# A change to a kernel

A Trainium2 kernel in raw Bass. Each change is traced through the code before it is run; then its result is given, and at the end why.

## The inputs

The reference program's inputs, by name, type and shape:

~~~text
L0_attn_x: float32 [16, 512, 128]
L0_attn_Wq: float32 [128, 128]
L0_attn_bq: float32 [128]
L0_attn_Wk: float32 [128, 128]
L0_attn_bk: float32 [128]
L0_attn_Wv: float32 [128, 128]
L0_attn_bv: float32 [128]
L0_attn_Wo: float32 [128, 128]
L0_attn_bo: float32 [128]
L0_attn_phase: float32 [16, 3]
L0_attn_threshold: float32 []
L0_attn_temperature: float32 []
L0_ffn_weight: float32 [128, 128]
L0_ffn_bias: float32 [128]
~~~

## The kernel

This version passes the check below. Parts that the changes do not touch are left out, as marked.

~~~python
import math
from contextlib import ExitStack
import numpy as np
import concourse.bass as bass
from concourse import mybir
ALU = mybir.AluOpType
ACT = mybir.ActivationFunctionType
AX = mybir.AxisListType
F32 = mybir.dt.float32
BF16 = mybir.dt.bfloat16
F8 = mybir.dt.float8e4
NH, HD = 16, 8
B, L, H = 16, 512, 128
T = L // 128
# ... lines 15 to 17 left out
NQ, QB = 4, 4
QT_ = QB * T
STEPS = 2 * QB
TICKS = NH * STEPS
BY_DRAM = NQ - 1
FIRST_TURNED = NH * BY_DRAM
GROUPS = ((0, 3), (3, 5), (5, 6))
TERMS = len(GROUPS) * 2
PART_ROWS = 2 * HD
QK_ROWS = TERMS * PART_ROWS
ALL_ROWS = QK_ROWS + 2
K_COL = (0, 0, 1, 2)
K_COLS = 3
# ... lines 31 to 36 stand in the diff
Q_SCALE = HD ** -0.5 / LOG_WEIGHT
LIFT, MAX_BOUND = 200.0, 200.0
LEAST_SUM = 1e-36
FP6_MAX = 7.5
F8_SHIFT = 2.0 ** 6
WHOLE = 1.5 * 2.0 ** 23
TWO_PI = 2.0 * math.pi
PI_A, PI_B = 6.28125, 0.0019350051879882812
PI_C = TWO_PI - PI_A - PI_B
K_STAT, K_NEWTON, K_QUANT = 2 * T + 1, 3, 9
N_CONSTS = 10
STAGE = {0: 8, 1: 14, 2: 15, 3: 12, 4: 0, 5: 1, 6: 2, 7: 3, 8: 9, 9: 4, 10: 5, 11: 6, 12: 7, 13: 10, 14: 11, 15: 13}
# ... lines 49 to 57 stand in the diff
             to_grid_ve=17, from_grid_ve=19, turn_pe=(22, 24, 28, 32), xd_copy_act=(22, 24, 28, 32),
             ffn_pe=(24, 27, 31, 35), add_ve=(25, 28, 32, 36), stats1_ve=(27, 29, 33, 37), lnexp1_act=(31, 39),
             rstd1_ve=(33, 41), norm_ve=(41, 57, 73, 89))
LATE = ((dict(stats_ve=(50, 52), lnexp_act=54, rstd_ve=60, centre_ve=64, reduce_ve=66, scales_ve=68, to_grid_ve=72,
              from_grid_ve=74, turn_pe=(82, 90), xd_copy_act=(82, 90), ffn_pe=(84, 92), add_ve=(85, 93),
              stats1_ve=(88, 96), lnexp1_act=98, rstd1_ve=99),
         dict(stats_ve=(82, 83), lnexp_act=87, rstd_ve=91, centre_ve=97, reduce_ve=98, scales_ve=101, to_grid_ve=104,
              from_grid_ve=106, turn_pe=(110, 118), xd_copy_act=(110, 118), ffn_pe=(112, 120), add_ve=(113, 121),
              stats1_ve=(114, 122), lnexp1_act=124, rstd1_ve=125)),
        (dict(stats_ve=(1, 2), lnexp_act=4, rstd_ve=10, centre_ve=32, reduce_ve=33, scales_ve=34, to_grid_ve=40,
              from_grid_ve=41, turn_pe=(57, 81), xd_copy_act=(57, 81), ffn_pe=(60, 84), add_ve=(61, 85),
              stats1_ve=(62, 86), lnexp1_act=88, rstd1_ve=89),
# ... lines 70 to 84 left out
def macaron_kernel(nc, x, Wq, bq, Wk, bk, Wv, bv, Wo, bo, phase, threshold, temperature,
                   w_ffn, b_ffn, pos, out):
    with ExitStack() as ctx:
# ... lines 88 to 95 left out
        PART = sb("PART", [128, 8192], BF16)
# ... lines 97 to 99 left out
        OTS = sb("OTS", [128, L], F32)
# ... lines 101 to 130 left out
        def big(at, size):
            return BIG[:, at:at + size]
        E = big(0, 16384).rearrange("p (s j k l) -> p s j k l", s=2, j=QB, k=T)
        LNM = big(16384, 4096).rearrange("p (s k l) -> p s k l", s=2, k=T)
        AT = big(20480, 4096).rearrange("p (s j t n) -> p s j t n", s=2, j=QB, t=T)
        X = [X0[:, :, :, :], big(24576, 2048).rearrange("p (j t n) -> p j t n", j=QB, t=T),
             big(26624, 2048).rearrange("p (j t n) -> p j t n", j=QB, t=T), X3[:, :, :, :]]
        KT = big(28672, 2048).bitcast(BF16).rearrange("p (s c l) -> p s c l", s=2, c=4)
        QT = big(30720, 2048).bitcast(BF16).rearrange("p (s c l) -> p s c l", s=2, c=4)
        ROWS, INV = (big(20480 + 2048 * i, 2048).rearrange("p (j l) -> p j l", j=QB) for i in range(2))
        SUMS = big(22528, 2 * QB * NH * L // 128).rearrange("p (i x) -> p i x", i=2)
        def stage(h):
            return big(2048 * STAGE[h], 2048)
        XNT = PART[:, 0:1024].bitcast(F32)
        QF = PART[:, 1024:2048].bitcast(F32)
        KF = PART[:, 2048:3072].bitcast(F32)
        QPN = PART[:, 3072:6144].rearrange("p (a s l) -> p a s l", a=3, s=2)
        KP = PART[:, 6144:7680].rearrange("p (a l) -> p a l", a=3)
        XNTS = [XNT, OTS[:, :]]
# ... lines 150 to 158 stand in the diff
        QM = [PART[:, 4096:8192].rearrange("p (h l) -> p h l", l=L),
              VX[:, 1].rearrange("p j t h d -> p (j t h d)")[:, 0:2048].bitcast(BF16)
              .rearrange("p (h l) -> p h l", l=L)]
        BOUND4 = Q8[1][:, :, :, :].rearrange("p j t n -> p (j t n)").bitcast(F32)[:, 0:QB * NH * T]\
            .rearrange("p (j h t) -> p j h t", j=QB, h=NH)
        CB4 = OTS[0:NH * T, :].bitcast(BF16).rearrange("p (e j l) -> p e j l", e=2, j=QB)
        KROW4 = Q8[1][:, :, :, :].rearrange("p j t n -> p (j t n)").bitcast(F32)[:, QB * NH * T:QB * NH * T + QB * NH]\
            .rearrange("p (j h) -> p j h", j=QB)
        BROW4 = Q8[1][:, :, :, :].rearrange("p j t n -> p (j t n)").bitcast(BF16)[:, 640:640 + QB * NH * T]\
            .rearrange("p (j h t) -> p j h t", j=QB, h=NH)
        room = big(20480, 4096)
        TA = room[:, 0:8 * LC].rearrange("p (i l) -> p i l", l=LC)
# ... lines 171 to 179 left out
        Q_D = nc.dram_tensor("q_parts", [2, 128, 3, 2, QB, L], BF16).ap()
        K_D = nc.dram_tensor("k_parts", [2, 128, 3, 2, K_COLS, L], BF16).ap()
        O_D = nc.dram_tensor("head_rows", [2, NH, 128 // QB, QB, L], F32).ap()
        INV_D = nc.dram_tensor("inverse_sums", [NH, QB, L], F32).ap()
        SHIFT_D = nc.dram_tensor("shift_rows", [2, 2, QB, NH, L], BF16).ap()
        S_PS = ps("S_PS", [128, 2, 2, L])
        O_PS = ps("O_PS", [128, L])
        P_PS = ps("P_PS", [128, L])
        R_PS = ps("R_PS", [128, L])
        F_PS = ps("F_PS", [128, L])
        s = {}
        for n in """angles_in consts_in zero_set zeros_out ones_set con_set o_zero ident_made vx_ones
# ... lines 192 to 198 stand in the diff
                at_turned at_copied y_psum xa_bo x_after xb_biased out_sent
                top_turned flag_found flag_ready rows_zeroed
                max_scores max_found max_parts max_turned max_row max_in""".split():
            s[n] = ctx.enter_context(nc.semaphore(n))
        for n, k in [("x_in", 4), ("trig_in", 2), ("trig_more", 2), ("stats", 3), ("lnexp", 3), ("rstd", 3), ("quant", 2), ("xd_turned", 2),
                     ("xd_copied", 2), ("ffn_psum", 2), ("ffn_added", 2), ("stack_in", 2), ("lnm_in", 2)]:
            for i in range(k):
                s[f"{n}{i}"] = ctx.enter_context(nc.semaphore(f"{n}{i}"))
        for g in GROUP_SIZE:
            s[f"lnm_out_{g}"] = ctx.enter_context(nc.semaphore(f"lnm_out_{g}"))
        def past(count):
            return count > 0
        def settle(ve):
            ve.memset(CON[:, 3:4], 0.0)
        class Count:
            def __init__(self, eng, name, before=0):
                self.eng, self.sem, self.n = eng, s[name], before
            def __call__(self, ins, wait=True):
                ins.then_inc(self.sem, 1)
                self.n = self.n + 1
                if wait:
                    self.eng.wait_ge(self.sem, self.n)
        def head_of(m):
            return HEAD_ORDER[m % NH]
        def store_names(n):
            return ("first_out_q", "first_out_k") if n == 0 else ("parts_out_q", "parts_out_k")
        def stack_name(m):
            return "first_stack" if m == 0 else f"stack_in{m % 2}"
        def copied(t):
            return t % HALF_TILES >= FIRST_COPIED[t // HALF_TILES]
        def lnm_stored(engine, h):
            g = OUT_GROUP[h]
            engine.wait_ge(s[f"lnm_out_{g}"], 16 * GROUP_SIZE[g])
        def is_short(n):
            return n < NQ
        def x_of(n):
            return X[n] if is_short(n) else X[0]
        def slot_of(n):
            return n % 2 if is_short(n) else 0
        def at_of(n):
            return X[0] if n == BY_DRAM else AT[:, 0]
# ... lines 240 to 244 left out
        def calls_before(n, k):
            return sum(calls_of(i, k) for i in range(n))
# ... lines 247 to 266 left out
        def general_path(engine, body):
            engine.wait_ge(s["flag_ready"], 2)
            passed = engine.value_load(FLAG[0:1, 0:1], min_val=0, max_val=1)
            with engine.If(passed > 0):
                for n in range(NQ, 2 * NQ):
                    body(n)
        block = ctx.enter_context(nc.Block())
        def store_q(engine, n, j):
            ns = 2 if is_short(n) and j < QB - 1 else 1
            g = n * QB + j
            engine.wait_ge(s["q_hi"], g + 1)
            engine.wait_ge(s["q_mid"], g + 1)
            engine.wait_ge(s["q_lo"], g + 1)
            if ns == 2:
                engine.wait_ge(s["q_neg"], n * (QB - 1) + j + 1)
            engine.dma_start(Q_D[slot_of(n), :, :, j % 2, j:j + ns, :].rearrange("p a s l -> p a (s l)"),
                         qpn_of(n, j)[:, :, 0:ns, :].rearrange("p a s l -> p a (s l)")).then_inc(s[store_names(n)[0]], 16)
        def store_k(engine, n, j):
            g = n * QB + j
            engine.wait_ge(s["k_hi"], g + 1)
# ... lines 287 to 293 stand in the diff
            if m >= 2:
                engine.wait_ge(s["s_ready"], STEPS * (m - 1))
            if m % NH == 0 or m == 1:
                engine.wait_ge(s[store_names(n)[0]], 16 * QB * max(n, 1))
                engine.wait_ge(s[store_names(n)[1]], K_STORES * max(n, 1))
            head = slice(HD * h, HD * h + HD)
            for a, b in GROUPS:
                rows = slice(PART_ROWS * a, PART_ROWS * b)
                engine.dma_start(KT[rows, slot, 0:K_COLS, :].rearrange("p c l -> p (c l)"),
                                 K_D[slot_of(n), head, 3 - (b - a):3].rearrange("d a e c l -> d (a e) (c l)"))\
                      .then_inc(s[stack_name(m)], 16)
                engine.dma_start(QT[rows, slot, :, :].rearrange("p c l -> p (c l)"),
                                 Q_D[slot_of(n), head, 0:b - a].rearrange("d a e c l -> d (a e) (c l)"))\
                      .then_inc(s[stack_name(m)], 16)
        def load_shift(engine, m):
            n, h, slot = m // NH, head_of(m), m % 2
            if n == 0:
                engine.wait_ge(s["first_out_shift"], 16)
            elif m % NH == 0:
                engine.wait_ge(s["bound_out"], 16 * QB * n)
            engine.dma_start(QT[QK_ROWS:ALL_ROWS, slot, :, :], SHIFT_D[n % 2, :, :, h, :])\
                  .then_inc(s[stack_name(m)], 16)
        @block.sync
        def _(sp):
# ... lines 318 to 338 left out
            def store_mask(h):
                g = OUT_GROUP[h]
                sp.wait_ge(s["ln_mask"], MASK_ORDER.index(h) + 1)
                sp.dma_start(LNM_D[h], stage(h)).then_inc(s[f"lnm_out_{g}"], 16)
            def store_shift(n, j):
                g, ns = n * QB + j, 1 if j == QB - 1 else 2
                sp.wait_ge(s["bound_copied"], g - QB + 2)
                sp.dma_start(SHIFT_D[slot_of(n), j % 2, j:j + ns, :, :].rearrange("s h (t l) -> (h t) s l", t=T),
                             CB[:, 0:ns, :]).then_inc(s["bound_out"], 16)
            def load_mask(m):
                slot, h = m % 2, head_of(m)
                if is_short(m // NH):
                    sp.wait_ge(s["seeded"], T * (m - 1))
                    if m < NH:
                        lnm_stored(sp, h)
                        lnm_stored(sp, HEAD_ORDER[slot])
                sp.dma_start(LNM[:, slot, :, :].rearrange("p k l -> p (k l)"), LNM_D[h]).then_inc(s[f"lnm_in{slot}"], 16)
            def store_o(m):
                n, h = m // NH, head_of(m)
# ... lines 358 to 361 left out
            def load_sums(n):
# ... lines 363 to 366 left out
                else:
                    lnm_stored(sp, 13)
# ... lines 369 to 390 left out
            def head(m):
# ... lines 392 to 413 left out
                if m == 2:
                    store_mask(15)
                    sp.wait_ge(s["val_ready"], 2 * HALF_TILES)
                    load_x(3)
                if m == 3:
                    lnm_stored(sp, 15)
# ... lines 420 to 432 left out
            def general(n):
# ... lines 434 to 437 left out
                sp.wait_ge(s["parts_out_q"], 16 * QB * n)
                sp.wait_ge(s["parts_out_k"], K_STORES * n)
                for i in range(NH):
# ... lines 441 to 446 left out
                    sp.dma_start(QT[QK_ROWS:ALL_ROWS, slot, :, :].rearrange("p c l -> p (c l)"), CT[:, :])\
# ... lines 448 to 455 left out
            sp.dma_start(SHIFT_D[1, 1, 0, :, :], zeros[0:NH, :]).then_inc(s["zeros_out"], 16)
# ... lines 457 to 460 left out
            def load_functions(M, i, half, copy, name):
                for a, b in GROUPS:
# ... lines 463 to 469 left out
            load_functions(QM, 0, 1, 0, "trig_in")
            sp.wait_ge(s["trig_out_k"], 16)
            for half in range(2):
                for copy in range(1, COPIES):
                    load_functions(QM, 0, half, copy, "trig_more")
                    load_functions(KM, 1, half, copy, "trig_more")
            for h in MASK_ORDER[0:7]:
                store_mask(h)
            lnm_stored(sp, 3)
            load_x(1)
            store_mask(0)
            for h in range(9, 13):
# ... lines 482 to 488 stand in the diff
            for j in range(QB):
                store(NQ - 1, j)
            sp.wait_ge(s["out_sent"], 16 * B)
            sp.wait_ge(s["flag_ready"], 2)
            with sp.If(sp.value_load(FLAG[0:1, 0:1], min_val=0, max_val=1) > 0):
                for e, j in ((1, 2), (0, 1), (0, 3)):
                    sp.dma_start(Q_D[0, :, :, e, j, :], Q_D[1, :, :, 1, 0, :])\
                      .then_inc(s["rows_zeroed"], 16)
                sp.wait_ge(s["rows_zeroed"], 16 * 3)
            general_path(sp, general)
            sp.wait_ge(s["flag_ready"], 2)
# ... lines 500 to 502 left out
        def _(pool):
# ... lines 504 to 517 left out
                add_bias(x_of(n)[:, j, :, :], BO, "xa_bo")
            def bias_after(n, js=range(QB)):
                calls = calls_of(n, 2)
                for j in js:
                    pool.wait_ge(s["quant1"], (calls_before(n, 2) + j * calls // QB) * K_QUANT + 1)
                    add_bias(x_of(n)[:, j, :, :], BFH, "xb_biased")
            def square(n, j, q):
                g = n * QB + j
                pool.wait_ge(s[f"{q}_f"], g + 1)
                pool.wait_ge(s["ffn_psum0"], (n + 1) * QB)
                pool.wait_ge(s["norms_q"], g)
                F_, i = (QF, 0) if q == "q" else (KF, 1)
# ... lines 530 to 536 stand in the diff
                    pool.wait_ge(s[f"{q}_sq"], g + 1)
# ... lines 538 to 544 stand in the diff
            def chain(n, j):
                if is_short(n) and n:
                    square(n, j, "q")
                residue(n, j, "q")
                if is_short(n) and n:
                    square(n, j, "k")
                lo_part(n, j, "q")
                residue(n, j, "k")
                lo_part(n, j, "k")
            def general(n):
                bias_before(n)
                for j in range(QB):
# ... lines 557 to 562 left out
            pool.wait_ge(s["val_ready"], HALF_TILES)
            lnm_stored(pool, 1)
            pool.wait_ge(s["xa_biased"], QB)
            pool.memset(KT[QK_ROWS:ALL_ROWS, :, :, :], 1.0).then_inc(s["ones_set"], 1)
            pool.wait_ge(s["ones_set"], 1)
            for j in range(QB):
                residue(0, j, "q")
                lo_part(0, j, "q")
                residue(0, j, "k")
                store_q(pool, 0, j)
                lo_part(0, j, "k")
                store_k(pool, 0, j)
# ... lines 575 to 580 stand in the diff
            pool.memset(VX[:, 1, :, :, :, HD:HD + 1], 1.0).then_inc(s["vx_ones"], 1)
            def batch(n, j):
                chain(n, j)
                start_after(n, j)
            bias_before(1)
            batch(1, 0)
            batch(1, 1)
            bias_before(2, range(0, 2))
            batch(1, 2)
            batch(1, 3)
            bias_before(2, range(2, 4))
            batch(2, 0)
# ... lines 593 to 609 left out
        def _(act):
# ... lines 611 to 623 left out
            def xd_copy0(n, j):
                act.wait_ge(s["xd_turned0"], n * QB + j + 1)
                if n in (2, 3):
# ... lines 627 to 630 left out
                    if j == 2:
                        act.wait_ge(s["norms_q"], n * QB)
                elif j >= 2:
                    act.wait_ge(s["ffn_psum0"], n * QB + j - 1)
                elif j == 0 and is_short(n):
                    act.wait_ge(s["norms_q"], n * QB)
                elif j == 1 and not is_short(n):
# ... lines 638 to 645 left out
            def full_part(n, j, q):
                g = n * QB + j
                F_, i, scale = (QF, 0, Q_SCALE) if q == "q" else (KF, 1, 1.0)
                act.wait_ge(s[f"{q}_psum"], g + 1)
                if past(g):
                    act.wait_ge(s[f"{q}_lo"], g)
                act.activation(F_, chain_bank(n, j)[:, :], ACT.Identity, bias=BQK[:, i:i + 1], scale=scale)\
                   .then_inc(s[f"{q}_f"], 1)
            def bound_exp(n, j):
                g = n * QB + j
                c = g - QB + 1
                act.wait_ge(s["bound_sq"], (c + 1) * 3)
                act.activation(BOUND[:, :, :], BOUND[:, :, :], ACT.Ln).then_inc(s["bound_exp"], 1)
                act.wait_ge(s["bound_exp"], 2 * c + 1)
                act.activation(BOUND[:, :, :], BOUND[:, :, :], ACT.Exp, scale=0.5).then_inc(s["bound_exp"], 1)
            def first_bound_exp():
                act.wait_ge(s["bound_sq"], 3)
# ... lines 663 to 676 stand in the diff
                act.wait_ge(s["bound_out"], 16 * (g - QB))
                for i, scale in ((0, 1.0), (1, -1.0)):
                    ins = act.activation(CB[:, i, :], R_PS[0:NH * T, 0:128], ACT.Copy, scale=scale)
                ins.then_inc(s["bound_copied"], 1)
            def exp_step(m, k):
# ... lines 682 to 690 stand in the diff
                   .then_inc(s["e_ready"], 1)
            def o_copy(m):
                act.wait_ge(s["pv_done"], T * (m + 1))
                if m > FIRST_TURNED:
                    act.wait_ge(s["o_turned"], m - FIRST_TURNED)
                elif past(m):
                    act.wait_ge(s["o_out"], 16 * m)
                else:
                    act.wait_ge(s["first_out_shift"], 16)
                act.activation(OTS[:, :], O_PS[:, :], ACT.Identity, bias=CON[:, 2:3]).then_inc(s["o_copied"], 1)
            def at_copy(n, j):
                g = n * QB + j
                act.wait_ge(s["at_turned"], g - QB * BY_DRAM + 1)
                if is_short(n) and n == NQ - 1:
                    if j >= 2:
                        act.wait_ge(s["y_psum"], g - 1)
                    else:
                        act.wait_ge(s["norms_q"], QB * NQ)
                elif past(g):
# ... lines 710 to 713 left out
            def xd_copy1(n, j):
# ... lines 715 to 723 left out
                elif past(g):
# ... lines 725 to 732 left out
            def ln_mask(i):
                a = stage(MASK_ORDER[i])
                act.wait_ge(s["sigmoids"], 2 * i + 2)
                act.activation(a, a, ACT.Ln, bias=CON[:, 1:2]).then_inc(s["ln_mask"], 1)
# ... lines 737 to 803 left out
            act.dma_start(TRIG_D[1].rearrange("a f h (c l) -> (h c) (a f) l", l=LC),
                          FKP[:, :, :, :].rearrange("p a f l -> p (a f) l")).then_inc(s["trig_out_k"], 16)
            act.wait_ge(s["trig_out_k"], 16)
            for half in range(2):
                for a, b in GROUPS:
                    act.dma_start(KM[half][FUNCS * a:FUNCS * b, :, :],
                                  TRIG_D[1, 3 - (b - a):3, :, 8 * half:8 * half + 8, :]
                                  .rearrange("a f h l -> (a f) h l")).then_inc(s[f"trig_in{half}"], 16)
            lnexp(0, 0, 0)
            act.wait_ge(s["temp_ready"], 3)
            for t in range(HALF_TILES):
                sigmoid(t)
# ... lines 816 to 824 stand in the diff
            for i in range(8, 16):
# ... lines 826 to 833 stand in the diff
            o_copy(NQ * NH - 1)
            for j in range(QB):
                at_copy(NQ - 1, j)
                if j == 3:
                    lnexp(NQ - 1, 2, 0)
            lnexp(NQ - 1, 2, 1)
            for j in range(QB):
                xd_copy1(NQ - 1, j)
            general_path(act, general)
        @block.vector
        def _(ve):
            TT = ve.tensor_tensor
# ... lines 846 to 893 left out
            m_(ve.tensor_scalar(TEMP[:, 2:3], TEMP[:, 1:2], 1.0 / COPIES, None, ALU.mult))
# ... lines 895 to 906 left out
            for F_, P_, order, name in ((FQ, FQP, (0, 1, 2), "trig_q"), (FK, FKP, (2, 1, 0), "trig_k")):
                for i, part in enumerate(order):
                    n_(ve.tensor_copy(P_[:, part, :, :], F_[:, :, :]))
                    if i < 2:
                        n_(TT(F_[:, :, :], F_[:, :, :], P_[:, part, :, :], ALU.subtract))
# ... lines 912 to 936 left out
            def centre(n, f, e=0):
# ... lines 938 to 942 left out
                elif f == 1:
# ... lines 944 to 980 left out
                xj = x_of(n)[:, j, :, :]
                bank = first_bank(n, j) if f == 0 else epilogue_bank(n, j)
                TT(xj, bank[:, :].rearrange("p (t n) -> p t n", t=T), xj, ALU.add).then_inc(s[f"ffn_added{f}"], 1)
            def stats1(n, j):
                ve.wait_ge(s["ffn_added0"], n * QB + j + 1)
                stats(n, 1, j)
            def norm(n, j):
                ve.wait_ge(s["xd_turned0"], (n + 1) * QB)
                ve.wait_ge(s["rstd1"], K_NEWTON * (2 * n + j // 2 + 1))
                for t in range(T):
                    i = QB * j + t
                    ve.tensor_scalar(XC[:, j, t, :], x_of(n)[:, j, t, :], MV[:, 1, i, 0:1], RS[:, 1, 3, i:i + 1],
# ... lines 993 to 999 stand in the diff
                        if j == 1:
                            lnm_stored(ve, 4)
                        else:
                            ve.wait_ge(s["first_out_q"], 16 * (j - 1))
                    elif q == "q":
                        ve.wait_ge(s["first_out_q"], 16 * QB)
# ... lines 1006 to 1018 stand in the diff
                if is_short(n) and j < QB - 1:
                    ve.wait_ge(s["q_lo"], n * QB + j + 1)
                    ve.wait_ge(s["q_mid"], n * QB + j + 1)
                    ve.tensor_scalar(qpn_of(n, j)[:, :, 1, :], qpn_of(n, j)[:, :, 0, :], -1.0, None, ALU.mult).then_inc(s["q_neg"], 1)
            def v_part(n, j):
                ve.wait_ge(s["v_psum"], n * QB + j + 1)
                if not is_short(n):
                    ve.wait_ge(s["pv_done"], T * NH * n)
                elif n >= 2:
                    ve.wait_ge(s["pv_done"], T * NH * (n - 1))
                ve.wait_ge(s["vx_ones"], 2 if is_short(n) and n > 0 else 1)
                TT(VX[:, slot_of(n), j, :, :, 0:HD],
                   chain_bank(n, j)[:, :].rearrange("p (t h d) -> p t h d", t=T, d=HD),
                   BV[:, None, :].to_broadcast((128, T, H)).rearrange("p t (h d) -> p t h d", d=HD), ALU.add)\
                    .then_inc(s["v_ready"], 1)
            def k_top(n, j):
                g = n * QB + j
                ve.wait_ge(s["norms_k"], g + 1)
# ... lines 1037 to 1039 left out
            def bound_sq(n, j):
                g = n * QB + j
                ve.wait_ge(s["norms_q"], g + 1)
# ... lines 1043 to 1060 left out
            def first_bounds_sq():
                ve.wait_ge(s["norms_q"], QB)
# ... lines 1063 to 1078 left out
            def first_bounds_copy():
                ve.wait_ge(s["bound_turned"], QB)
                c = Count(ve, "cb_set")
                c(ve.memset(CB4[:, 1, 0, :], 0.0), wait=False)
                for j in range(QB):
                    for i, scale in ((0, 1.0), (1, -1.0))[0:2 if j < QB - 1 else 1]:
                        c(ve.tensor_scalar(CB4[:, j % 2, j + i, :], R_PS[0:NH * T, 128 * j:128 * j + 128], scale,
                                           None, ALU.mult), wait=False)
                ve.wait_ge(s["cb_set"], c.n)
                ve.sem_inc(s["bound_copied"], 1)
            def seed(m, pair):
# ... lines 1090 to 1094 left out
                else:
                    ve.wait_ge(s["ln_mask"], MASK_ORDER.index(head_of(m)) + 1)
                    ve.wait_ge(s["sigmoids"], 2 * HALF_TILES)
                for i in range(2):
                    ve.tensor_copy(S_PS[:, pair, i, :], LNM[:, slot, 2 * pair + i, :]).then_inc(s["seeded"], 1)
            def o_norm(m):
                n, h, i = m // NH, head_of(m), m - FIRST_TURNED
# ... lines 1102 to 1305 left out
            def first_xnt(j):
                ve.wait_ge(s["xn_turned"], j + 1)
                ve.wait_ge(s["val_ready"], HALF_TILES)
# ... lines 1309 to 1313 left out
            def first_full(j, q):
                F_, i, scale = (QF, 0, Q_SCALE) if q == "q" else (KF, 1, 1.0)
# ... lines 1316 to 1318 left out
                ve.tensor_scalar(F_, chain_bank(0, j)[:, :], scale, BQK[:, i:i + 1], ALU.mult, ALU.add)\
                  .then_inc(s[f"{q}_f"], 1)
            def first_square(j, q):
                F_, i = (QF, 0) if q == "q" else (KF, 1)
                ve.wait_ge(s[f"{q}_f"], j + 1)
                ve.wait_ge(s["ffn_psum0"], QB)
                if j:
                    ve.wait_ge(s["norms_q"], j)
                TT(SQR[:, i, :], F_, F_, ALU.mult).then_inc(s[f"{q}_sq"], 1)
# ... lines 1328 to 1407 left out
        def _(pe):
# ... lines 1409 to 1418 left out
            def turn_xd0(n, j):
                pe.wait_ge(s["quant0"], (calls_before(n, 0) + j * calls_of(n, 0) // QB + 1) * K_QUANT)
                if n in (2, 3):
                    pe.wait_ge(s["ffn_added0"], n * QB + j)
                    if j < 2 and n == 3:
                        tick = LATE[1][0]["turn_pe"][j]
                        pe.wait_ge(s["bound_copied"], 1 + QB + bounds_before(1, tick))
                    if j == 2:
                        pe.wait_ge(s["v_ready"], QB * n)
                elif j >= 2:
                    pe.wait_ge(s["ffn_added0"], n * QB + j - 1)
                elif past(n):
                    pe.wait_ge(s["v_ready"], QB * n)
# ... lines 1432 to 1434 left out
            def ffn0(n, j):
                pe.wait_ge(s["xd_copied0"], n * QB + j + 1)
                rows_product(first_bank(n, j), first_turned(n, j), WDT, "ffn_psum0")
            def turn_xn(n, j):
# ... lines 1439 to 1441 left out
                if is_short(n) and n == 0:
                    if j >= 2:
                        pe.wait_ge(s["v_ready"], j - 1)
                elif past(g):
                    pe.wait_ge(s["v_ready"], g)
                turn(chain_bank(n, j), XC[:, j, :, :], "xn_turned")
            def project_q(n, j):
                pe.wait_ge(s["xnt_ready"], n * QB + j + 1)
                pe.matmul(chain_bank(n, j)[:, :], WQ[:, :], XNTS[j % 2] if n == 0 else XNT, start=True, stop=True).then_inc(s["q_psum"], 1)
            def project_k(n, j):
                pe.wait_ge(s["q_f"], n * QB + j + 1)
                pe.matmul(chain_bank(n, j)[:, :], WK[:, :], XNTS[j % 2] if n == 0 else XNT, start=True, stop=True).then_inc(s["k_psum"], 1)
            def project_v(n, j):
                pe.wait_ge(s["k_f"], n * QB + j + 1)
                rows_product(chain_bank(n, j), XNTS[j % 2] if n == 0 else XNT, WV, "v_psum")
            def norms_k(n, j):
# ... lines 1458 to 1466 left out
                else:
                    pe.wait_ge(s["bound_copied"], g - QB + 1)
                pe.matmul((O_PS if n == 0 else R_PS)[0:NH, :], HSEL[:, :], SQR[:, 1, :], start=True, stop=True)\
                  .then_inc(s["norms_k"], 1)
            def norms_q(n, j):
# ... lines 1472 to 1476 left out
                pe.matmul(R_PS[:, at + 64:at + 64 + NH], ONES[:, :], KDIAG[:, :], start=True, stop=True)\
                  .then_inc(s["norms_q"], 1)
            def turn_bound(n, j):
                g = n * QB + j
                pe.wait_ge(s["bound_row"], 3 * (g - QB + 2))
                pe.wait_ge(s["bound_copied"], g - QB + 1)
                pe.matmul(R_PS[0:NH * T, 0:128], BROW[:, :, :].rearrange("p h t -> p (h t)"), IDB[:, :],
                          start=True, stop=True).then_inc(s["bound_turned"], 1)
            def turn_first_bounds():
                pe.wait_ge(s["bound_row"], 3)
                for j in range(QB):
                    pe.matmul(R_PS[0:NH * T, 128 * j:128 * j + 128], BROW4[:, j].rearrange("p h t -> p (h t)"),
                              IDB[:, :], start=True, stop=True).then_inc(s["bound_turned"], 1)
# ... lines 1490 to 1498 stand in the diff
                for i in range(2):
                    kb = 2 * pair + i
                    if j == 0:
                        pe.wait_ge(s["seeded"], T * m + kb + 1)
                    mm = pe.matmul(S_PS[:, pair, i, :], KT[0:ALL_ROWS, slot, K_COL[j], 128 * kb:128 * kb + 128],
                                   QT[0:ALL_ROWS, slot, j, :], start=False, stop=True, skip_group_check=True)
                mm.then_inc(s["s_ready"], 1)
            def weighted(m, kb):
                n, h = m // NH, head_of(m)
                if kb == 0:
                    if m % NH == 0:
                        pe.wait_ge(s["v_ready"], (n + 1) * QB)
# ... lines 1511 to 1514 left out
                for j in range(QB):
                    mm = pe.matmul(O_PS[32 * j:32 * j + HD + 1, :], VX[:, slot_of(n), j, kb, h, :],
                                   E[:, m % 2, j, kb, :], start=kb == 0, stop=kb == T - 1)
                mm.then_inc(s["pv_done"], 1)
            def turn_o(m):
                pe.wait_ge(s["o_copied"], m + 1)
                if m == FIRST_TURNED:
                    pe.wait_ge(s["bound_copied"], 1 + QB * (NQ - 1))
# ... lines 1523 to 1527 left out
            def turn_at(n, j):
# ... lines 1529 to 1535 left out
                elif j:
# ... lines 1537 to 1555 left out
            def turn_xd1(n, j):
# ... lines 1557 to 1562 left out
                elif j:
# ... lines 1564 to 1568 left out
            def background(q, tick):
                if q == 0:
                    if tick in FIRST["turn_pe"]:
                        turn_xd0(1, FIRST["turn_pe"].index(tick))
                    if tick in FIRST["ffn_pe"]:
                        ffn0(1, FIRST["ffn_pe"].index(tick))
                for j, c in enumerate(CHAINS[q]):
                    n = q + 1
                    if tick == c + SECOND[q]["turn_pe"]:
                        turn_xn(n, j)
                    if tick == c + SECOND[q]["q_pe"]:
                        project_q(n, j)
                    if tick == c + SECOND[q]["k_pe"]:
                        project_k(n, j)
                    if tick == c + SECOND[q]["v_pe"]:
                        project_v(n, j)
                    if tick == c + SECOND[q]["norms_k_pe"]:
                        norms_k(n, j)
                    if tick == c + SECOND[q]["norms_q_pe"]:
                        norms_q(n, j)
                    if tick == c + SECOND[q]["turn_bound_pe"]:
                        turn_bound(n, j)
                if q < len(LATE):
                    for e, at in enumerate(LATE[q]):
                        if tick in at["turn_pe"]:
                            turn_xd0(q + 2, 2 * e + at["turn_pe"].index(tick))
                        if tick in at["ffn_pe"]:
                            ffn0(q + 2, 2 * e + at["ffn_pe"].index(tick))
# ... lines 1597 to 1617 left out
            def stack_ready(u, slot):
                pe.wait_ge(s[f"stack_in{slot}"], K_LOADS * (NQ * NH // 2 - 1 + slot) + (K_LOADS - 16) * (u // 2 + 1))
            def max_scores(n, h):
# ... lines 1621 to 1623 left out
                for c in range(QB):
                    if c:
                        pe.wait_ge(s["max_found"], u * QB + c)
                    for qb in range(T):
                        mm = pe.matmul(S_PS[:, qb // 2, qb % 2, :], QT[0:QK_ROWS, slot, c, 128 * qb:128 * qb + 128],
                                       KT[0:QK_ROWS, slot, K_COL[c], :], start=True, stop=True)
# ... lines 1630 to 1635 left out
            def general(n):
                for j in range(QB):
                    turn_xd0(n, j)
                    ffn0(n, j)
                for j in range(QB):
                    turn_xn(n, j)
                    project_q(n, j)
                    project_k(n, j)
                    project_v(n, j)
                for h in range(NH):
# ... lines 1646 to 1648 left out
                    for k in range(STEPS):
                        c, pair = k // 2, k % 2
                        pe.wait_ge(s["seeded"], T * NQ * NH + STEPS * u + k + 1)
                        for i in range(2):
                            kb = 2 * pair + i
                            mm = pe.matmul(S_PS[:, pair, i, :], KT[0:ALL_ROWS, slot, K_COL[c], 128 * kb:128 * kb + 128],
                                           QT[0:ALL_ROWS, slot, c, :], start=False, stop=True, skip_group_check=True)
# ... lines 1656 to 1662 left out
                    out_product(n, j)
                for j in range(QB):
                    turn_xd1(n, j)
                    ffn1(n, j)
            def val(t):
                h, pair = MASK_ORDER[t // 2], t % 2
                if t >= 2:
                    pe.wait_ge(s["sigmoids"], t - 1)
                n_ = FUNCS * TERMS * (COPIES if copied(t) else 1)
                for i in range(2):
                    kb = 2 * pair + i
                    mm = pe.matmul(S_PS[:, t % 2, i, :], KM[h // 8][0:n_, h % 8, 128 * kb:128 * kb + 128],
# ... lines 1675 to 1696 stand in the diff
                    what(0, j)
            pe.wait_ge(s["trig_in1"], 96)
            val(HALF_TILES)
            val(HALF_TILES + 1)
# ... lines 1701 to 1712 stand in the diff
                    val(t)
                    t = t + 1
                what(0, j)
            turn_first_bounds()
            for q in range(NQ):
                attention(q)
            last = NQ * NH - 1
            for kb in range(T):
                weighted(last, kb)
            turn_o(last - 1)
            turn_o(last)
            for j in range(0, QB, 2):
# ... lines 1725 to 1758 left out
~~~

## The check

Each version is built for the chip and then run in the instruction-level simulator with its race detector on. The run must end, and the outputs must be finite and agree with the reference within bounds. A version can fail by a data race, a semaphore race, a deadlock, NaN or inf, wrong values, a read of memory that it has not written, or a refusal by the build. The simulator fills memory that was never written with NaN and refuses most reads of bytes that still belong to an earlier tile. The race detector takes semaphore waits and drains, with what follows from them, as order. Queue order serves between TensorE's matmuls and transposes, except in the row-tile case below; on another engine it does not order a compute instruction's write after an earlier compute instruction's read, whatever the distance. It also counts as data races, when nothing orders them, two engines on one PSUM bank and 32-partition quadrant, reads included; two matmuls from different row tiles of one tiling mode into one bank and quadrant; and two Pool instructions in which different Q7 cores both read or both write the same 16 partitions, the cores being counted from each operand's start partition. A wait on an engine's compute instruction covers its earlier compute instructions. Most reads of SBUF or PSUM bytes last written under another tensor's name are refused, padding included.

## Change 1, to the kernel above

~~~diff
--- before.py
+++ after.py
@@ -31,6 +31,7 @@
 K_COLS_OF = ((0,), (0, 1), (1, 2), (2,))
 K_STORES = 16 * sum(len(c) for c in K_COLS_OF)
 K_LOADS = 16 * (2 * len(GROUPS) + 1)
+FIRST_LOADS = 16 * (2 * len(GROUPS) + T)
 CH = 128 // NH
 LC = L // CH
 LOG_WEIGHT = 0.3
@@ -49,9 +50,9 @@
 MASK_ORDER = [1, 2, 4, 5, 6, 7, 3, 0, 8, 9, 10, 11, 12, 13, 14, 15]
 HEAD_ORDER = [0, 8, 1, 2, 3, 4, 5, 6, 7, 9, 10, 11, 12, 13, 14, 15]
 HALF_TILES = 16
-BOUNDS_AT = 13
-COPIES, FIRST_COPIED = 3, (10, 2)
-OUT_GROUP = {1: "h", 2: "a", 4: "i", 5: "a", 6: "a", 7: "a", 3: "b", 0: "c", 8: "d", 9: "e", 10: "e", 11: "e",
+BOUNDS_AT = 10
+COPIES, FIRST_COPIED = 3, (12, 2)
+OUT_GROUP = {1: "h", 2: "a", 4: "i", 5: "i", 6: "a", 7: "a", 3: "b", 0: "c", 8: "d", 9: "e", 10: "e", 11: "e",
              12: "e", 13: "f", 14: "f", 15: "g"}
 GROUP_SIZE = {g: list(OUT_GROUP.values()).count(g) for g in "abcdefghi"}
 FIRST = dict(stats_ve=(0, 2, 4, 8), centre_ve=9, lnexp_act=10, rstd_ve=12, reduce_ve=14, scales_ve=16,
@@ -150,9 +151,13 @@
         QPN_ODD = big(0, 1536).bitcast(BF16).rearrange("p (a s l) -> p a s l", a=3, s=2)
         def qpn_of(n, j):
             return QPN_ODD if n == 0 and j % 2 else QPN
+        KP_ODD = big(2048, 768).bitcast(BF16).rearrange("p (a l) -> p a l", a=3)
+        def kp_of(n, j):
+            return KP_ODD if n == 0 and j % 2 else KP
+        def k_parts_of(n, j):
+            return [kp_of(n, j)[:, 2 - a, :] for a in range(3)]
         def q_parts_of(n, j):
             return [qpn_of(n, j)[:, a, 0, :] for a in range(3)]
-        K_PARTS = [KP[:, 2 - a, :] for a in range(3)]
         SQR = XDT[0][:, :].bitcast(BF16).rearrange("p (i l) -> p i l", i=2)
         KM = [PART[:, 0:4096].rearrange("p (h l) -> p h l", l=L),
               X3[:, :, :, :].rearrange("p j t n -> p (j t n)").bitcast(BF16).rearrange("p (h l) -> p h l", l=L)]
@@ -192,7 +197,7 @@
                 w_grid w_turned bias_halved
                 trig_v trig_args sines trig_q trig_k trig_out_q trig_out_k temp_ready val_ready sigmoids ln_mask
                 xa_biased xn_ready xn_turned xnt_ready q_psum k_psum v_psum q_f k_f q_sq k_sq
-                q_hi k_hi q_r1 k_r1 q_mid k_mid q_lo k_lo q_neg first_out_q first_out_k first_out_shift first_rows first_stack parts_out_q parts_out_k v_ready
+                q_hi k_hi q_r1 k_r1 q_mid k_mid q_lo k_lo q_neg first_out_q first_out_k first_out_shift first_stack parts_out_q parts_out_k v_ready
                 guard_set norms_k k_top norms_q bound_sq bound_exp bound_row bound_turned bound_copied cb_set bound_out
                 seeded s_ready e_ready pv_done o_copied o_turned o_rd o_normed
                 o_out sums_in inverted inverse_out rows_in inverse_in at_ready
@@ -287,7 +292,7 @@
             engine.wait_ge(s["k_mid"], g + 1)
             engine.wait_ge(s["k_lo"], g + 1)
             for col in K_COLS_OF[j]:
-                engine.dma_start(K_D[slot_of(n), :, :, j % 2, col, :], KP[:, :, :])\
+                engine.dma_start(K_D[slot_of(n), :, :, j % 2, col, :], kp_of(n, j)[:, :, :])\
                   .then_inc(s[store_names(n)[1]], 16)
         def load_stack(engine, m):
             n, h, slot = m // NH, head_of(m), m % 2
@@ -482,7 +487,7 @@
                 store_mask(h)
             load_stack(sp, 1)
             load_shift(sp, 1)
-            sp.wait_ge(s["first_stack"], K_LOADS - 16)
+            sp.wait_ge(s["first_stack"], FIRST_LOADS)
             store_mask(8)
             for m in range(NQ * NH):
                 head(m)
@@ -530,7 +535,7 @@
                 pool.tensor_tensor(SQR[:, i, :], F_, F_, ALU.mult).then_inc(s[f"{q}_sq"], 1)
             def residue(n, j, q):
                 g = n * QB + j
-                F_, hi = (QF, q_parts_of(n, j)[0]) if q == "q" else (KF, K_PARTS[0])
+                F_, hi = (QF, q_parts_of(n, j)[0]) if q == "q" else (KF, k_parts_of(n, j)[0])
                 pool.wait_ge(s[f"{q}_f"], g + 1)
                 pool.wait_ge(s[f"{q}_hi"], g + 1)
                 if is_short(n):
@@ -538,7 +543,7 @@
                 pool.tensor_tensor(F_, F_, hi, ALU.subtract).then_inc(s[f"{q}_r1"], 1)
             def lo_part(n, j, q):
                 g = n * QB + j
-                F_, P_ = (QF, q_parts_of(n, j)) if q == "q" else (KF, K_PARTS)
+                F_, P_ = (QF, q_parts_of(n, j)) if q == "q" else (KF, k_parts_of(n, j))
                 pool.wait_ge(s[f"{q}_r1"], g + 1)
                 pool.wait_ge(s[f"{q}_mid"], g + 1)
                 pool.tensor_tensor(P_[2], F_, P_[1], ALU.subtract).then_inc(s[f"{q}_lo"], 1)
@@ -575,6 +580,12 @@
             pool.wait_ge(s["zeros_out"], 16 * 3)
             lnm_stored(pool, 2)
             load_stack(pool, 0)
+            pool.wait_ge(s["bound_copied"], 1)
+            for t in range(T):
+                pool.dma_start(QT[QK_ROWS:ALL_ROWS, 0, :, 128 * t:128 * t + 128],
+                               CB4[T * head_of(0) + t:T * head_of(0) + t + 1, :, :, :]).then_inc(s["first_stack"], 16)
+            pool.dma_start(SHIFT_D[0].rearrange("e j h (t l) -> (h t) (e j) l", t=T),
+                           CB4.rearrange("p e j l -> p (e j) l")).then_inc(s["first_out_shift"], 16)
             for j in range(QB):
                 start_after(0, j)
             pool.wait_ge(s["val_ready"], 2 * HALF_TILES)
@@ -663,14 +674,6 @@
                 act.activation(BOUND4, BOUND4, ACT.Ln).then_inc(s["bound_exp"], 1)
                 act.wait_ge(s["bound_exp"], 1)
                 act.activation(BOUND4, BOUND4, ACT.Exp, scale=0.5).then_inc(s["bound_exp"], 1)
-            def first_shifts():
-                act.wait_ge(s["bound_copied"], 1)
-                h = head_of(0)
-                for t in range(T):
-                    act.dma_start(QT[QK_ROWS:ALL_ROWS, 0, :, 128 * t:128 * t + 128], CB4[T * h + t:T * h + t + 1, :, :, :])\
-                       .then_inc(s["first_rows"], 16)
-                act.dma_start(SHIFT_D[0].rearrange("e j h (t l) -> (h t) (e j) l", t=T),
-                              CB4.rearrange("p e j l -> p (e j) l")).then_inc(s["first_out_shift"], 16)
             def bound_copy(n, j):
                 g = n * QB + j
                 act.wait_ge(s["bound_turned"], g + 1)
@@ -682,9 +685,10 @@
                 act.wait_ge(s["s_ready"], STEPS * m + k + 1)
                 j, pair = k // 2, k % 2
                 if k == 0 and m < 2:
-                    lnm_stored(act, (5, 9)[m])
+                    lnm_stored(act, (6, 9)[m])
                 if k == 0 and m == 0:
                     act.wait_ge(s["first_out_q"], 16 * QB)
+                    act.wait_ge(s["first_out_k"], K_STORES)
                 if j == 0 and m >= 2:
                     act.wait_ge(s["pv_done"], T * (m - 2) + 2 * pair + 2)
                 act.activation(E[:, m % 2, j, 2 * pair:2 * pair + 2, :], S_PS[:, pair, :, :], ACT.Exp, scale=LOG_WEIGHT)\
@@ -816,9 +820,9 @@
             act.wait_ge(s["con_set"], 3)
             act.preload_act_table_set("natural_log_exp_and_others")
             for i in range(8):
-                ln_mask(i)
                 if i in (0, 2):
                     lnexp(0, 1, i // 2)
+                ln_mask(i)
             for t in range(HALF_TILES, 2 * HALF_TILES):
                 sigmoid(t)
             act.preload_act_table_set("natural_log_exp_and_others")
@@ -826,8 +830,6 @@
                 ln_mask(i)
                 if i == BOUNDS_AT:
                     first_bound_exp()
-                if i == BOUNDS_AT + 1:
-                    first_shifts()
             for q in range(NQ):
                 attention(q)
             o_copy(NQ * NH - 2)
@@ -993,7 +995,7 @@
                                      ALU.subtract, ALU.mult).then_inc(s["xn_ready"], 1)
             def hi_part(n, j, q):
                 g = n * QB + j
-                F_, P_ = (QF, q_parts_of(n, j)) if q == "q" else (KF, K_PARTS)
+                F_, P_ = (QF, q_parts_of(n, j)) if q == "q" else (KF, k_parts_of(n, j))
                 ve.wait_ge(s[f"{q}_f"], g + 1)
                 if past(g):
                     if q == "q" and n == 0:
@@ -1006,13 +1008,15 @@
                         ve.wait_ge(s["parts_out_q"], 16 * (g - QB))
                     else:
                         stores = 16 * sum(len(a) for a in K_COLS_OF[:j])
+                        if n == 0:
+                            stores = 16 * sum(len(a) for a in K_COLS_OF[:j - 1])
                         ve.wait_ge(s["first_out_k"], K_STORES if n else stores)
                         if n:
                             ve.wait_ge(s["parts_out_k"], K_STORES * (n - 1) + stores)
                 ve.tensor_copy(P_[0], F_).then_inc(s[f"{q}_hi"], 1)
             def mid_part(n, j, q):
                 g = n * QB + j
-                F_, P_ = (QF, q_parts_of(n, j)) if q == "q" else (KF, K_PARTS)
+                F_, P_ = (QF, q_parts_of(n, j)) if q == "q" else (KF, k_parts_of(n, j))
                 ve.wait_ge(s[f"{q}_r1"], g + 1)
                 ve.tensor_copy(P_[1], F_).then_inc(s[f"{q}_mid"], 1)
             def negative(n, j):
@@ -1490,9 +1494,7 @@
             def scores(m, k):
                 j, pair, slot = k // 2, k % 2, m % 2
                 if k == 0:
-                    pe.wait_ge(s[stack_name(m)], K_LOADS * (m // 2 + m % 2) if m else K_LOADS - 16)
-                    if m == 0:
-                        pe.wait_ge(s["first_rows"], 16 * T)
+                    pe.wait_ge(s[stack_name(m)], K_LOADS * (m // 2 + m % 2) if m else FIRST_LOADS)
                     pe.wait_ge(s["ones_set"], 1)
                 if j:
                     pe.wait_ge(s["e_ready"], STEPS * m + k - 1)
@@ -1675,22 +1677,22 @@
                                    QM[h // 8][0:n_, h % 8, :], start=True, stop=True)
                 mm.then_inc(s["val_ready"], 1)
             pe.wait_ge(s["trig_in0"], 96)
-            for t in range(6):
+            for t in range(8):
                 val(t)
             turn_xd0(0, 0)
             turn_xd0(0, 1)
-            val(6)
-            val(7)
+            val(8)
+            val(9)
             pe.wait_ge(s["w_grid"], 14)
             pe.transpose(R_PS[:, 0:H], WG[:, 5, :], IDENT[:, :]).then_inc(s["w_turned"], 1)
-            val(8)
+            val(10)
             pe.wait_ge(s["w_grid"], 15)
             ffn0(0, 0)
             ffn0(0, 1)
-            val(9)
-            pe.wait_ge(s["trig_more0"], 96 * (COPIES - 1))
-            steps = {10: (turn_xd0, 2, 3), 11: (ffn0, 2), 12: (ffn0, 3)}
-            for t in range(10, HALF_TILES):
+            steps = {11: (turn_xd0, 2, 3), 12: (ffn0, 2), 13: (ffn0, 3)}
+            for t in range(11, HALF_TILES):
+                if t == FIRST_COPIED[0]:
+                    pe.wait_ge(s["trig_more0"], 96 * (COPIES - 1))
                 val(t)
                 what, *js = steps.get(t, (None,))
                 for j in js:
@@ -1701,12 +1703,12 @@
             if COPIES > 1:
                 pe.wait_ge(s["trig_more1"], 96 * (COPIES - 1))
             steps = [(0, turn_xn, 0), (0, project_q, 0), (0, turn_xn, 1), (0, project_k, 0), (0, project_v, 0),
-                     (0, project_q, 1), (0, norms_k, 0), (2, norms_q, 0),
-                     (1, project_k, 1), (0, turn_xn, 2), (1, project_v, 1), (0, project_q, 2), (0, norms_k, 1),
+                     (0, project_q, 1), (0, norms_k, 0), (0, norms_q, 0),
+                     (0, project_k, 1), (2, turn_xn, 2), (1, project_v, 1), (0, project_q, 2), (1, norms_k, 1),
                      (2, norms_q, 1),
-                     (1, project_k, 2), (0, turn_xn, 3), (1, project_v, 2), (0, project_q, 3), (0, norms_k, 2),
+                     (1, project_k, 2), (1, turn_xn, 3), (1, project_v, 2), (0, project_q, 3), (1, norms_k, 2),
                      (2, norms_q, 2),
-                     (2, project_k, 3), (2, project_v, 3), (0, norms_k, 3), (0, norms_q, 3)]
+                     (1, project_k, 3), (1, project_v, 3), (0, norms_k, 3), (0, norms_q, 3)]
             t = HALF_TILES + 2
             for tiles, what, j in steps:
                 for _ in range(tiles):
~~~

### Trace

1. The hunks, in order.
- `FIRST_LOADS = 16 * (2 * len(GROUPS) + T)` is new.
- `BOUNDS_AT` goes 13→10, `FIRST_COPIED` goes to (12, 2), and mask 5 moves from group a to group i.
- `KP_ODD` at `big(2048, 768)`, `kp_of` and `k_parts_of` replace `K_PARTS`; store_k, residue, lo, hi and mid follow.
- `first_rows` is dropped; sp and PE wait `first_stack` at FIRST_LOADS.
- The row and shift DMAs move from Activation (`first_shifts`) to Pool.
- exp_step waits masks (6, 9) and `first_out_k`.
- lnexp moves ahead of ln_mask.
- hi_part's k wait for n = 0 drops one iteration.
- The PE val/step interleave changes.

2. Counts. FIRST_LOADS = 16·(6+4) = 160. `load_stack(pool, 0)` issues two DMAs for each of three groups, 96, and the new loop issues T = 4 more, 64. Total 160, with no other printed writer of `first_stack`; `load_shift(sp, 1)` goes to `stack_in1`. Both waits ask for the full total, so no partial count is read. This closes.

3. Moved DMAs: are they legal and ordered on Pool? They are plain bf16 copies from SBUF to SBUF and to DRAM with the same access patterns as before. The Trainium skill's DMA page allows plain DMAs from GpSimd. The source CB4 is written by Vector; `ve.wait_ge(s["cb_set"], c.n)` and then `ve.sem_inc(s["bound_copied"], 1)` precede Pool's `wait_ge(s["bound_copied"], 1)`. Destination rows 96–97 of QT slot 0 lie in stage slot 15 (mask 2), which Pool has waited for with `lnm_stored(pool, 2)`. The stack loads write rows 0–95, which are disjoint.

4. Activation loses its own `bound_copied` wait. Can a later increment meet Pool's wait for 1? The next one, `bound_copy(1, 0)`, needs `bound_turned` 5, whose PE matmul waits `bound_copied` ≥ g−QB+1 = 1. It is ordered after the Vector increment. OTS is rewritten by o_copy after `pv_done`, which follows scores(0), which follows `first_stack` 160, and after `first_out_shift` 16. Both readers of CB4 are done. This closes.

5. Does Pool's new wait make a cycle? `bound_copied` needs turn_first_bounds, which follows all 32 vals, and first_bound_exp on Activation after ln_mask(10). The vals need sigmoids, all issued before ln_mask(8). The bounds need the four projection chains, whose Pool parts precede the wait. Delayed behind it are `start_after(0, j)` and the second `vx_ones`; the printed user of that is `v_part` for n > 0. The start_after body is left out. On sp, masks 11 and 12 wait for ln_mask after the bounds, and nothing printed in the bound chain waits for those stores. No printed cycle exists.

6. KP_ODD: 768 fp32 columns are 1536 bf16 = 3·512, columns 2048–2815 of BIG, stage slot 1, which is mask 5. Is its mask stored first? Group i is now {4, 5}, size 2, so `lnm_stored(ve, 4)` in hi_part(0, 1, "q") waits 32, both stores. The k part comes later, if Vector runs q before k; the PE order (project_k waits q_f) fits that, while the calls themselves are left out. Mid and lo follow hi through k_r1 and k_mid. The bytes stay under the name BIG.

7. E slot 0 covers columns 0–8191, stage slots 0–3, masks 4, 5, 6, 7. `lnm_stored(act, 6)` is group a = {2, 6, 7}, 48. Masks 4 and 5 come through Vector's wait, q_hi, and `first_out_q` 64. E at j = 1 overwrites KP_ODD; store_k(0, 1) and (0, 3) read it. The added `act.wait_ge(s["first_out_k"], K_STORES)` = 96 is the full total 16·6. This closes.

8. hi_part k for n = 0. Stores per j are 1, 2, 2, 1. j = 1 now waits 0: a fresh buffer. j = 2 waits 16: store 0, the reader of KP. j = 3 waits 48: stores 0 and 1. The buffers match. Can other increments meet the 16? With the j = 1 wait gone, Pool may issue store_k(0, 1), two DMAs on the same semaphore, while store_k(0, 0) is in flight. The Trainium skill's DMA page warns that two DMAs in flight on one semaphore can fill a count early: on chip, +1s from engines that run ahead could make 16.

9. How does that sit beside `first_out_q`, waited at `16 * (j - 1)`? There j = 2 waits 16 with store_q(0, 1) possibly issued. Formerly store_q(0, 1) came after residue(0, 1, "k"), hence after `first_out_k` 16, a later DMA on the same Pool queue. By the skill's strongly ordered increments, with all 16 engines posting on SWDGE, that suggests store_q(0, 0) had landed. That link is now gone for q as well. The former order itself rested on completion along one Pool queue. If the detector keeps that order with whole increments, store 0 meets 16 first in both cases and k at 48 likewise; if it counts per engine, this is a semaphore race. The printed lines do not settle which, so this stays the open risk.

10. Vals. The first half runs 0–7, 8, 9, 10, then 11–15, sixteen in all; `trig_more0` is waited at t = 12, and `copied(t)` is first true at 12, so tiles 10 and 11 read only uncopied rows. The second step list sums to 2+1+1+2+1+1+1+1+2+1+1 = 14, and 18+14 = 32. The order of the chain steps is unchanged, so bank reuse order on PE is too.

11. lnexp(0, 1, 0) before ln_mask(0): it needs stats from ffn0(0, 0) and ffn0(0, 1), which follow PE tiles up to 10. Those vals need only sigmoids already ahead of it on Activation. hi_part's masks 4 and 5 are ln_mask indices 2 and 3, after lnexp(0, 1, 1), which does not depend on hi_part. No cycle.

12. Forecast. Totals, mask groups, buffer lifetimes and deadlock paths close on printed lines. The riskiest access is Vector's rewrite of KP at j = 2 under `first_out_k` ≥ 16. The line `stores = 16 * sum(len(a) for a in K_COLS_OF[:j - 1])` names the right store, and order on the one Pool queue has to carry the rest. A pass is more likely than not, with a semaphore race as the main alternative.

Verdict before the run: it passes the check (chance of passing: 60 in 100).

### Result

The version failed with a semaphore race.

~~~text
SemaphoreRace: DVE (I-7139) waits for semaphore $143 first_out_q >= 16, which can be met by Pool (I-2181) (incremented it to 16) and also by Pool (I-2204) (incremented it to 32): on hardware the wait may pass after either.
~~~

## Trying a fix

Step 9 found it: Vector's `first_out_q` >= 16 at j = 2 counts store 0 (I-2181, to 16), while store 1 (I-2204, to 32) is unordered. Step 8's `first_out_k` 16, and the 32 and 48 at j = 3, slip alike. Pool must order each store after the earlier ones.

~~~diff
--- before.py
+++ after.py
@@ -575,6 +575,10 @@
                 lo_part(0, j, "q")
                 residue(0, j, "k")
+                if j:
+                    pool.wait_ge(s["first_out_q"], 16 * j)
                 store_q(pool, 0, j)
                 lo_part(0, j, "k")
+                if j:
+                    pool.wait_ge(s["first_out_k"], 16 * sum(len(a) for a in K_COLS_OF[:j]))
                 store_k(pool, 0, j)
             pool.wait_ge(s["zeros_out"], 16 * 3)
~~~

Pool now waits for 16, 32, 48 on `first_out_q` and 16, 48, 80 on `first_out_k` before stores 1, 2, 3. Each wait asks for everything issued so far, so every later increment follows those that Vector's waits count. Only DMAs already issued are awaited, so no cycle arises. Vector still fills `KP_ODD` without waiting for store 0. The remaining risk is another fault hidden behind this one, in left-out lines or in the moved DMAs. Chance of passing: 80 in 100.

The patched version passed the check.

The check now reports no race on `first_out_q` or `first_out_k`, and no other fault; the k race was read from the code and never reported. It was not run on a chip. The patch cures the fault. It gives up two batches of q stores, or of k stores, in flight together. The waits at j = 3 (48, 80) are surplus: `store_q(0, 3)` and `store_k(0, 3)` already follow Vector's waits for 32 and 48. One semaphore per buffer would keep the overlap. No hunk was tested alone.

## Why change 1 failed

In the kernel before the change, `hi_part(0, 1, "k")` waited for `store_k(0, 0)` in full, and `residue(0, 1, "k")`, hence `store_q(0, 1)`, came after it. Strongly ordered increments made that cover `store_q(0, 0)`.

The Trainium skill's DMA page decides the case: two DMAs in flight can fill one count early, each engine posting its own +1. By that page Vector could overwrite `QPN` on a chip while `store_q(0, 0)` still reads it (not run).

The trace in hindsight. Step 9 reached the mechanism but left it open, and step 12 forecast a pass because "order on the one Pool queue has to carry the rest".

Step 9 is right that the former order "rested on completion along one Pool queue", but that does not make the two cases alike. Formerly a full count on a later DMA was awaited before `store_q(0, 1)` was issued. After the change, 16 can be a sum over two stores in flight. The warning cited in step 8 already decides this; the printed issue order on Pool and the j = 1 value of `stores`, 0, show it.

Step 12 also ranked the `KP` wait as riskiest; the message names `first_out_q`. The k waits had the same fault, though no message shows it.

To carry over. When double buffering relaxes a wait, list every semaphore, the relaxed wait's own included, whose partial count relied on that wait to keep the next DMA from being issued. A partial count on a semaphore shared by two DMAs in flight does not show that the first has landed.
